# A change to a kernel

A Trainium2 kernel in raw Bass. Each change is traced through the code before it is run; then its result is given, and at the end why.

## The inputs

The reference program's inputs, by name, type and shape:

~~~text
x: float32 [16, 64, 128]
ctx_1024: float32 [16, 64, 128]
mask_BxS2_ik0: int32 [16, 64]
L0_xattn_w_q: float32 [128, 128]
L0_xattn_w_kv: float32 [128, 256]
L0_xattn_w_proj: float32 [128, 128]
L0_xattn_b_proj: float32 [128]
L0_xattn_g_x: float32 [128]
L0_xattn_b_x: float32 [128]
L0_xattn_g_kv: float32 [128]
L0_xattn_b_kv: float32 [128]
L0_ffn_Wq: float32 [16, 128, 64]
L0_ffn_Wk: float32 [16, 128, 64]
L0_ffn_Wv: float32 [16, 8, 128, 64]
L0_ffn_Wo: float32 [16, 8, 64, 128]
L0_ffn_Wsel_v: float32 [16, 8, 128]
L0_ffn_Wsel_o: float32 [16, 8, 128]
L0_ffn_ln1_g: float32 [128]
L0_ffn_ln1_b: float32 [128]
L0_ffn_ln2_g: float32 [128]
L0_ffn_ln2_b: float32 [128]
L0_ffn_W1: float32 [128, 512]
L0_ffn_b1: float32 [512]
L0_ffn_W2: float32 [512, 128]
L0_ffn_b2: float32 [128]
~~~

## The kernel

This version passes the check below. Parts that the changes do not touch are left out, as marked.

~~~python
from contextlib import ExitStack
import numpy as np
import concourse.bass as bass
from concourse import mybir
F32 = mybir.dt.float32
F32R = mybir.dt.float32r
BF16 = mybir.dt.bfloat16
I32 = mybir.dt.int32
ALU = mybir.AluOpType
ACT = mybir.ActivationFunctionType
AX_X = mybir.AxisListType.X
P = 128
BATCH, SEQ, DIM = 16, 64, 128
TILES = BATCH * SEQ // P
XH, XD = 16, 8
H, HD, E = 16, 64, 8
# ... lines 17 to 23 left out
QUADS = H // 4
SPLITS = 3
# ... lines 26 to 32 stand in the diff
def constants():
    c = np.zeros((P, C_END), np.float32)
    c[:, C_ID:C_ID + P] = np.eye(P)
    own = np.arange(P)[:, None] // XD % 4 == np.arange(4)[None]
    c[:, C_BLK:C_BLK + 4] = own * np.float32(XD ** -0.5)
# ... lines 38 to 53 left out
        part = (fill.view(np.uint32) & 0xFFFF0000).view(np.float32)
# ... lines 55 to 60 left out
    def __init__(self, sem, per, first=0):
        self.sem, self.per, self.first = sem, per, first
    def at(self, i, k=None):
        return i * self.per + (self.per if k is None else k) + self.first
class QuarterCount:
    def __init__(self, shared, last, per):
        self.shared, self.last, self.per = shared, last, per
    def of(self, n):
        return self.last if n == QUARTERS - 1 else self.shared
    def at(self, n, k=None):
        before = 0 if n == QUARTERS - 1 else n * self.per
        return self.of(n), before + (self.per if k is None else k)
class Room:
    def __init__(self, hat, nT, kT, v, qd, p, mx, att, rc, o, oT, X, X0, X1):
        self.hat, self.nT, self.kT, self.v, self.qd, self.p, self.mx = hat, nT, kT, v, qd, p, mx
        self.att, self.rc, self.o, self.oT, self.X, self.X0, self.X1 = att, rc, o, oT, X, X0, X1
# ... lines 77 to 97 left out
def build(nc, x, ctx_in, mask, w_x, Wq, Wk, Wv, Wo, Wsel, W1, W2, const_params, const_sel, const_fill, const_idb,
          out):
    st = ExitStack()
    with st:
        def sb(name, shape, dt=F32):
            return st.enter_context(nc.sbuf_tensor(name, shape, dt))
        def sem(name, per=1, first=0):
            return Count(st.enter_context(nc.semaphore(name)), per, first)
        def quarter_sem(name, per=1):
            shared, last = (st.enter_context(nc.semaphore(name + end)) for end in ("", "_last"))
# ... lines 108 to 114 left out
        identb = sb("identb", [P, P], BF16)
# ... lines 116 to 123 left out
        COL = {n: cols[:, k:k + 1] for k, n in enumerate(
# ... lines 125 to 130 left out
        x_all = sb("x_all", [P, TILES, DIM])
        c_all = sb("c_all", [P, TILES, DIM])
        src_all, x2_all = c_all, x_all
# ... lines 134 to 136 left out
        goT_all = sb("goT_all", [P, QUADS, TILES * P], BF16)
        x_bn = sb("x_bn", [P, 2, TILES, 6])
        x_mv = sb("x_mv", [P, 2, TILES, 2])
        x_ve = sb("x_ve", [P, 2, TILES])
        x_r = sb("x_r", [P, 2, TILES])
# ... lines 142 to 154 left out
        f_mv = sb("f_mv", [P, 2])
        f_ve = sb("f_ve", [P, 2])
        x2_s = sb("x2_s", [P, DIM])
        src_s = sb("src_s", [P, DIM])
        srcT_next = sb("srcT_next", [P, P])
        gate_next = sb("gate_next", [P, 2, H, E])
# ... lines 161 to 163 left out
        sg = sb("sg", [P, 2 * H, E])
        lg_e = sb("lg_e", [P, 2 * H, E])
        top = sb("top", [P, 2, 2 * H])
        eq = sb("eq", [P, 2 * H, E])
        oh1 = sb("oh1", [P, 2 * H, E])
# ... lines 169 to 177 stand in the diff
        v = sb("v", [P, H, HD + 1])
        gy = sb("gy", [P, 4, E, HD])
        f_rc = sb("f_rc", [P, H])
# ... lines 181 to 183 left out
        with ExitStack() as phase_1:
            def sb_1(name, shape, dt=F32):
                return phase_1.enter_context(nc.sbuf_tensor(name, shape, dt))
            wv_hi = sb_1("wv_hi", [P, H, E * HD], F32R)
            wv_lo = sb_1("wv_lo", [P, H, E * HD], F32R)
            qk = sb_1("qk", [P, 2 * H, HD])
            kT = sb_1("kT", [P, HP, P])
            p_f = sb_1("p_f", [P, H, SEQ])
# ... lines 192 to 199 left out
        o_sb = x_p
# ... lines 201 to 205 left out
        ps = st.enter_context(nc.psum_tensor("ps", [P, 8, 512], F32))
        Y = [ps[:, 0, :], ps[:, 1, :]]
        A = ps[:, 2:4, :].rearrange("p a b -> p (a b)")
        T = ps[:, 4:6, :].rearrange("p a b -> p (a b)")
        X = ps[:, 6:8, :].rearrange("p a b -> p (a b)")
        X0, X1 = ps[:, 6, :], ps[:, 7, :]
# ... lines 212 to 214 left out
        beside_room = Room(
            hat=spare[:, 0:2 * P].rearrange("p (a d) -> p a d", a=2),
            nT=spare[:, 2 * P:4 * P].rearrange("p (a d) -> p a d", a=2),
            kT=spare[:, 4 * P:5 * P], oT=kT[:, 0, :], o=kT[:, 1, :].rearrange("p (h d) -> p h d", d=XD),
            qd=spare[:, 8 * P:12 * P].rearrange("p (b a h s) -> p b a h s", b=2, a=2, h=2),
            v=v[:, :, HD - XD:HD + 1], p=p_f, mx=f_mx, att=att, rc=f_rc,
# ... lines 221 to 226 stand in the diff
                 ["sel", "x", "ctx", "mask", "vec", "xw", "qk", "wsel", "ff", "idb"]}
# ... lines 228 to 230 left out
        set_dve, set_pool = sem("set_dve"), sem("set_pool")
# ... lines 232 to 250 stand in the diff
        STEPS = HP * E
# ... lines 252 to 282 left out
        def first(i):
            return isinstance(i, int) and i == 0
# ... lines 285 to 313 left out
            sp.dma_start(Wq_sb[:], Wq).then_inc(loads["qk"].sem, 16)
            sp.dma_start(Wk_sb[:], Wk).then_inc(loads["qk"].sem, 16)
# ... lines 316 to 332 left out
        def _(pe):
# ... lines 334 to 345 left out
            def x_scores(j, half):
# ... lines 347 to 351 left out
                def eight_heads(g0, g1):
                    for k in range(4):
                        pair, b = k // 2, k % 2
                        for g in (g0, g1):
                            at = SEQ * (2 * (2 * g + pair) + b)
                            mm = pe.matmul(r.X[:, at:at + SEQ],
                                           r.qd[32 * g:32 * g + 32, b, pair].rearrange("p h s -> p (h s)"),
                                           r.kT[32 * g:32 * g + 32, SEQ * b:SEQ * b + SEQ], start=False,
                                           stop=(g % 2 == 1 and k == 3), skip_group_check=True)
# ... lines 361 to 368 stand in the diff
                else:
                    pe.wait_ge(xs_sa.sem, xs_sa.at(j))
                    eight_heads(1, 3).then_inc(xs_s.sem, 1)
            def x_ptrans(j):
                r = at_room(j)
                pe.wait_ge(xs_e.sem, xs_e.at(j))
                for k in range(8):
                    mm = pe.transpose(r.X[:, P * k:P * k + P], r.p[:, 2 * k:2 * k + 2, :].rearrange(
# ... lines 377 to 398 left out
            def g_transpose(g):
                pe.wait_ge(fs_src.sem, fs_src.at(g))
                pe.transpose(X1[:, 3 * P:4 * P], src_s[:], ident).then_inc(g_tp.sem, 1)
            def g_logits(g):
                pe.wait_ge(g_srcT.sem, g_srcT.at(g))
                pe.matmul(X1[:, P:3 * P], srcT_next[:], wsel_sb[:], start=True, stop=True).then_inc(g_g.sem, 1)
            def f_project(i):
# ... lines 406 to 412 stand in the diff
                                       w[:, 8 * c:8 * c + 8, :].rearrange("p h s -> p (h s)"),
                                       start=True, stop=True)
                    mm.then_inc(done.sem, 1)
# ... lines 416 to 429 left out
            def f_turn(i, half, dst, done):
                pe.wait_ge(f_ra.sem, f_ra.at(i, 2 * half + 2))
                for k in range(8):
                    mm = pe.transpose(dst[:, P * k:P * k + P],
                                      qk[:, H * half + 2 * k:H * half + 2 * k + 2, :].rearrange(
                                          "p h s -> p (h s)"), ident)
                mm.then_inc(done.sem, 1)
# ... lines 437 to 442 stand in the diff
                    pe.wait_ge(f_otev.sem, f_otev.at(i, 0))
                f_turn(i, 1, T, f_kt)
            def f_scores(i, half):
# ... lines 446 to 448 left out
                for n in range(HP * half, HP * (half + 1)):
                    for a in range(2):
                        k, b = (n + HP * a) % H // 2, n % 2
                        rows, at = slice(HD * a, HD * a + HD), SEQ * (2 * k + b)
                        mm = pe.matmul(A[rows, at:at + SEQ], q_T[rows, k, SEQ * b:SEQ * b + SEQ],
                                       kT[rows, k, SEQ * b:SEQ * b + SEQ], start=True, stop=True)
                if half == 1:
                    mm.then_inc(f_s.sem, 1)
            def f_ptrans(i):
                pe.wait_ge(f_e.sem, f_e.at(i))
                for k in range(8):
# ... lines 460 to 473 stand in the diff
                    pe.wait_ge(f_att.sem, f_att.at(i))
                    pe.wait_ge(f_es.sem, f_es.at(i))
                    if not (isinstance(i, int) and i == TILES - 1):
                        pe.wait_ge(f_qkev.sem, f_qkev.at(i + 1))
                for n in range(H // 2 * half, H // 2 * (half + 1)):
                    for b in range(2):
                        h, rows = (n + H // 2 * b) % H, slice(SEQ * b, SEQ * b + SEQ)
                        mm = pe.matmul(ps[rows, 2 + h // 7, (HD + 1) * (h % 7):(HD + 1) * (h % 7 + 1)],
                                       att[rows, h, :], v[rows, h, :], start=True, stop=True)
                if half == 1:
# ... lines 484 to 489 stand in the diff
                mm.then_inc(f_ot.sem, 1)
            def tile(i, d, g, x):
                if not first(i):
# ... lines 493 to 505 left out
                if g is not None:
                    g_logits(g)
# ... lines 508 to 517 stand in the diff
                f_value(i, 7)
                if x is not None:
# ... lines 520 to 561 left out
            pe.wait_ge(loads["qk"].sem, 32)
# ... lines 563 to 635 left out
            def tail_second(n, k):
                pe.wait_ge(*t_relu.at(n, k + 1))
                mm = pe.matmul(tail_banks(n)[0], W2_sb[:, k, :], hT[k][:, columns(n)], start=(k == 0), stop=(k == 3))
# ... lines 639 to 651 left out
            def first_half(s):
                if s == 0:
                    d_values(last, 0)
                if s == 1:
# ... lines 656 to 667 stand in the diff
        def _(act):
            def x_norm(j):
                r = at_room(j)
                act.wait_ge(xs_tp.sem, xs_tp.at(j))
                act.activation(r.nT[:, 0, :], r.X0[:, 0:P], ACT.Identity, bias=COL["b_x"],
                               scale=COL["g_x"]).then_inc(xs_n.sem, 1)
                act.activation(r.nT[:, 1, :], r.X0[:, P:2 * P], ACT.Identity, bias=COL["b_kv"],
# ... lines 675 to 682 stand in the diff
                act.activation(r.att[:].rearrange("p h s -> p (h s)"), r.X, ACT.Copy).then_inc(xs_att.sem, 1)
            def x_ot_copy(j):
                r = at_room(j)
                act.wait_ge(xs_ot.sem, xs_ot.at(j))
                act.activation(r.oT[:], r.X1[:, 0:P], ACT.Copy).then_inc(xs_otc.sem, 1)
            def g_src(g):
                if not first(g):
                    act.wait_ge(f_low.sem, f_low.at(g, 0))
                act.wait_ge(g_tp.sem, g_tp.at(g))
                act.activation(srcT_next[:], X1[:, 3 * P:4 * P], ACT.Copy).then_inc(g_srcT.sem, 1)
            def g_logit(g):
# ... lines 694 to 699 stand in the diff
                    act.wait_ge(f_y.sem, f_y.at(i, 0))
                act.activation(srcT[:], srcT_next[:], ACT.Copy).then_inc(f_srcT.sem, 1)
                act.activation(srcT_hi[:], srcT_next[:], ACT.Copy).then_inc(f_srcT.sem, 1)
            def f_take_gates(i):
# ... lines 704 to 714 stand in the diff
            def f_q_copy(i):
                act.wait_ge(f_qt.sem, f_qt.at(i))
                act.activation(q_T[:].rearrange("p k s -> p (k s)"), A, ACT.Copy).then_inc(f_qb.sem, 1)
            def f_k_copy(i):
# ... lines 719 to 733 stand in the diff
                act.activation(oT_all[:, :, bass.ds(i * P, P)], T.rearrange("p (h t) -> p h t", h=HP),
                               ACT.Copy).then_inc(f_otev.sem, 1)
# ... lines 736 to 739 left out
            def tile(i, d, g, x):
                if not first(i):
                    f_take_src(i)
                    f_take_gates(i)
                    f_q_out(i)
# ... lines 745 to 759 stand in the diff
                f_exps(i)
                if isinstance(i, int) and i == TILES - 1:
# ... lines 762 to 769 left out
            def round_wv(lo, hi):
                for k in range(lo, hi):
                    act.wait_ge(ld_wv[k].sem, 16)
                    act.activation(wv_hi[:, 2 * k:2 * k + 2, :], wv_raw[:, 2 * k:2 * k + 2, :],
# ... lines 774 to 779 stand in the diff
            x_exp(1)
            round_wv(2, 5)
# ... lines 782 to 795 stand in the diff
            tile(TILES - 2, TILES - 3, TILES - 1, None)
            tile(TILES - 1, TILES - 2, None, None)
# ... lines 798 to 811 left out
            def tail_gain(n):
                act.wait_ge(*t_zt.at(n))
                act.activation(y1T[:, columns(n)], tail_banks(n)[0], ACT.Identity, bias=COL["ln1_b"],
                               scale=COL["ln1_g"]).then_inc(t_y1.of(n), 1)
            def tail_relu(n, k):
                act.wait_ge(*t_h.at(n, k + 1))
                act.activation(hT[k][:, columns(n)], tail_banks(n)[1][k % 2], ACT.Relu,
                               bias=b1_sb[:, k:k + 1]).then_inc(t_relu.of(n), 1)
            def tail(n, k):
                if k == 0:
                    tail_gain(n)
# ... lines 823 to 830 stand in the diff
            act.wait_ge(loads["ff"].sem, 16 * FF_LOADS)
# ... lines 832 to 838 left out
        def _(dve):
            def x_stats(lo, hi):
                for j in range(lo, hi):
                    dve.bn_stats(x_bn[:, 0, j, :], x_all[:, j, :]).then_inc(xs_bn.sem, 1)
                    dve.bn_stats(x_bn[:, 1, j, :], c_all[:, j, :]).then_inc(xs_bn.sem, 1)
                dve.wait_ge(xs_bn.sem, 2 * hi)
# ... lines 845 to 859 stand in the diff
                dve.wait_ge(xs_proj.sem, xs_proj.at(j))
                q = r.X0[:, 2 * P:3 * P].rearrange("p (b o s) -> p b o s", b=2, o=1)
                dve.tensor_tensor(r.qd[:].rearrange("p b a h s -> p b (a h) s"), q.broadcast_to([P, 2, 4, SEQ]),
# ... lines 863 to 878 stand in the diff
                o = r.X.rearrange("p (a n) -> p a n", a=2)[:, :, 0:8 * (XD + 1)].rearrange("p a (h d) -> p a h d", h=8)
                rc = r.rc[:].rearrange("p (a h) -> p a h", a=2)
                dve.reciprocal(rc, o[:, :, :, XD]).then_inc(xs_rc.sem, 1)
# ... lines 882 to 884 left out
            def x_end(j):
                r = at_room(j)
                dve.wait_ge(xs_b.sem, xs_b.at(j))
                dve.wait_ge(xs_pj.sem, xs_pj.at(j))
                dve.tensor_tensor(x2_s[:], r.X1[:, P:2 * P], x2_s[:], ALU.add).then_inc(xs_x2.sem, 1)
# ... lines 890 to 904 stand in the diff
                dve.tensor_tensor(srcT_lo[:], srcT_next[:], srcT_hi[:].bitcast(F32),
                                  ALU.subtract).then_inc(f_low.sem, 1)
            def wide(t):
                return t.unsqueeze(2).broadcast_to([P, 2 * H, E])
            def g_top2(g, start, end):
                rank = rank_t.unsqueeze(1).broadcast_to([P, 2 * H, E])
                def at(step):
                    turn = start <= step < end
# ... lines 913 to 940 stand in the diff
                dve.wait_ge(f_qkev.sem, f_qkev.at(i, half + 1))
# ... lines 942 to 959 stand in the diff
                dve.wait_ge(f_y.sem, f_y.at(i, h + 1))
# ... lines 961 to 995 stand in the diff
                f_rope(i, 0)
# ... lines 997 to 1010 stand in the diff
                    g_top2(g, 0, 2)
                f_gate_value(i, 6)
                f_gate_value(i, 7)
                if x is not None:
                    x_soft(x)
                f_gate_value(i, 8)
                if g is not None:
# ... lines 1018 to 1034 stand in the diff
                    x_divide(x)
                f_gate_value(i, 15)
            def wv_low(k):
                dve.wait_ge(wv_rounded.sem, k + 1)
                dve.tensor_tensor(wv_lo[:, 2 * k:2 * k + 2, :], wv_raw[:, 2 * k:2 * k + 2, :],
                                  wv_hi[:, 2 * k:2 * k + 2, :].bitcast(F32), ALU.subtract).then_inc(wv_split_dve.sem, 1)
            dve.wait_ge(loads["x"].sem, 16)
            dve.wait_ge(loads["ctx"].sem, 16)
            x_stats(0, HEAD_TILES)
# ... lines 1044 to 1052 stand in the diff
            x_blocks(0)
            x_blocks(1)
            x_stats(HEAD_TILES, TILES)
# ... lines 1056 to 1062 left out
            x_end(0)
            x_src(0)
# ... lines 1065 to 1075 stand in the diff
            tile(TILES - 2, TILES - 3, TILES - 1, None)
            tile(TILES - 1, TILES - 2, None, None)
# ... lines 1078 to 1118 left out
            def tail(n, k):
# ... lines 1120 to 1127 left out
                elif k == 4:
                    tail_gain(n)
# ... lines 1130 to 1137 stand in the diff
                for s in range(STEPS):
                    dve.wait_ge(p_bc.sem, p_bc.at(hf, s + 1))
# ... lines 1140 to 1146 left out
                    dve.tensor_tensor(g_ring[s % RING], BC[s % 3],
                                      oT_all[:, s // E, hf * HTOK:(hf + 1) * HTOK], ALU.mult).then_inc(p_gm.sem, 1)
# ... lines 1149 to 1154 stand in the diff
            dve.tensor_copy(z2_t, src_all[:, HT:2 * HT, :]).then_inc(p_res.sem, 1)
            tail_bias()
# ... lines 1157 to 1159 left out
        def _(pool):
            def x_rstd(n, lo, hi):
# ... lines 1162 to 1167 left out
                pool.tensor_tensor(ve, var, eps, ALU.add).then_inc(xs_r.sem, 1)
                for k, (dst, a, b, op) in enumerate((
                        (r, ve, power, ALU.pow), (ve[:, 0], var[:, 0], r[:, 0], ALU.mult),
                        (ve[:, 0], ve[:, 0], r[:, 0], ALU.mult), (ve[:, 0], ve[:, 0], eps[:, 0], ALU.add),
# ... lines 1172 to 1177 stand in the diff
                pool.wait_ge(fs_r.sem, fs_r.at(j, 1))
                pool.tensor_tensor(f_ve[:, 1:2], f_ve[:, 0:1], powers[:, 0:1], ALU.pow).then_inc(fs_r.sem, 1)
            def g_gates(g):
                pool.wait_ge(g_top.sem, g_top.at(g))
# ... lines 1182 to 1193 left out
            def f_expert_sum(i, pair):
# ... lines 1195 to 1202 left out
                pool.tensor_tensor(v[:, 2 * pair:2 * pair + 2, 0:HD], g[:, :, 0, :], g[:, :, 1, :],
                                   ALU.add).then_inc(f_es.sem, 1)
            def tile(i, d, g, x):
                if g is not None:
# ... lines 1207 to 1212 stand in the diff
                    f_expert_sum(i, pair)
            pool.memset(powers[:], -0.5)
            pool.memset(eps_t[:], EPS)
            pool.memset(x_v[:], 1.0)
            pool.memset(v[:], 1.0)
# ... lines 1218 to 1224 stand in the diff
                                   wv_hi[:, 2 * k:2 * k + 2, :].bitcast(F32), ALU.subtract).then_inc(wv_split.sem, 1)
# ... lines 1226 to 1282 left out
~~~

## The check

Each version is built for the chip and then run in the instruction-level simulator with its race detector on. The run must end, and the outputs must be finite and agree with the reference within bounds. A version can fail by a data race, a semaphore race, a deadlock, NaN or inf, wrong values, a read of memory that it has not written, or a refusal by the build. The simulator fills memory that was never written with NaN and refuses most reads of bytes that still belong to an earlier tile.

## Change 1, to the kernel above

~~~diff
--- before.py
+++ after.py
@@ -26,7 +26,6 @@
 RING = 6
 EPS = 1e-5
 FILL = 1e9
-BIG = 1e30
 C_ID, C_BLK, C_COS, C_SIN, C_RANK, C_END = 0, 128, 132, 164, 196, 204
 C_COLS, C_ROWS = C_END, C_END + 16
 C_ALL = C_ROWS + 3 * DIM
@@ -169,9 +168,9 @@
         oh2 = sb("oh2", [P, 2 * H, E])
         l2 = lg_e
         kk = sb("kk", [P, 2 * H])
-        gate = sb("gate", [P, 2, H, E])
+        gate = sb("gate", [P, 2, 2, H, E])
         go3 = sb("go3", [P, QUADS, 4, 4, E], BF16)
-        go_r = sb("go_r", [P, H, E])
+        go_n = sb("go_n", [P, H, E])
         q_T = sb("q_T", [P, HP, P])
         f_mx = sb("f_mx", [P, H])
         att = sb("att", [P, H, SEQ])
@@ -221,6 +220,14 @@
             X=ps[:, 0:2, :].rearrange("p a b -> p (a b)"), X0=ps[:, 0, :], X1=ps[:, 1, :])
         def x_o_bank(r, h):
             return (r.X0, r.X1)[h // 8]
+        go_quads = go_n[:].rearrange("p (q h) e -> p q h e", q=QUADS)
+        def go_part(k):
+            return go3[:, :, :, k, :]
+        def o_banks():
+            return (ps[:, 2:4, 0:7 * (HD + 1)].rearrange("p a (h d) -> p a h d", h=7),
+                    ps[:, 4, 0:2 * (HD + 1)].rearrange("p (h d) -> p h d", h=2))
+        def gt_bank(i):
+            return (ps[:, 2, 0:2 * P] if i == TILES - 1 else X1[:, P:3 * P]).bitcast(BF16)
         def at_room(j):
             return beside_room if isinstance(j, int) and j == 1 else room
         loads = {n: sem("ld_" + n) for n in
@@ -232,19 +239,20 @@
         HEAD_TILES = 2
         xs_bn, xs_mv, xs_r, xs_hat = sem("xs_bn"), sem("xs_mv"), sem("xs_r", 7), sem("xs_hat", 2)
         xs_tp, xs_n, xs_proj = sem("xs_tp"), sem("xs_n", 2), sem("xs_proj")
-        xs_qk, xs_sa, xs_s = sem("xs_qk", 3), sem("xs_sa"), sem("xs_s")
-        xs_mx, xs_sub, xs_e, xs_pt = sem("xs_mx"), sem("xs_sub"), sem("xs_e"), sem("xs_pt")
+        xs_qk, xs_cv, xs_sa, xs_s = sem("xs_qk", 2), sem("xs_cv"), sem("xs_sa"), sem("xs_s")
+        xs_mx, xs_e, xs_pt = sem("xs_mx"), sem("xs_e"), sem("xs_pt")
         xs_att, xs_pv, xs_rc, xs_o = sem("xs_att"), sem("xs_pv"), sem("xs_rc"), sem("xs_o")
         xs_ot, xs_otc, xs_pj, xs_x2 = sem("xs_ot"), sem("xs_otc"), sem("xs_pj"), sem("xs_x2")
-        xs_b = sem("xs_b")
-        fs_bn, fs_mv, fs_r, fs_src = sem("fs_bn"), sem("fs_mv"), sem("fs_r", 2), sem("fs_src", 2)
-        g_tp, g_srcT, g_g, g_lg, g_top = sem("g_tp"), sem("g_srcT"), sem("g_g"), sem("g_lg"), sem("g_top", 11)
-        g_sig, g_gate = sem("g_sig", 2), sem("g_gate", 2)
+        xs_b, xs_keep = sem("xs_b"), sem("xs_keep")
+        fs_bn, fs_mv, fs_r, fs_src = sem("fs_bn"), sem("fs_mv"), sem("fs_r", 2), sem("fs_src")
+        fs_keep = sem("fs_keep")
+        g_tp, g_srcT, g_g, g_lg, g_top = sem("g_tp"), sem("g_srcT"), sem("g_g"), sem("g_lg"), sem("g_top", 12)
+        g_one, g_sig, g_gate = sem("g_one"), sem("g_sig"), sem("g_gate", 2)
         f_srcT, f_gate, f_q, f_k, f_qkev = sem("f_srcT", 2), sem("f_gate"), sem("f_q"), sem("f_k"), sem("f_qkev", 2)
         f_low = sem("f_low")
-        f_go, f_gt, f_got, f_rot, f_ra = sem("f_go", 4), sem("f_gt"), sem("f_got"), sem("f_rot", 4), sem("f_ra", 4)
+        f_go, f_gt, f_got, f_rot, f_ra = sem("f_go", 5), sem("f_gt"), sem("f_got"), sem("f_rot", 4), sem("f_ra", 4)
         f_qt, f_kt, f_qb, f_kb = sem("f_qt"), sem("f_kt"), sem("f_qb"), sem("f_kb")
-        f_s, f_m, f_sub, f_e = sem("f_s"), sem("f_m"), sem("f_sub"), sem("f_e")
+        f_s, f_m, f_e = sem("f_s"), sem("f_m"), sem("f_e")
         f_pt, f_att, f_pv, f_rcs = sem("f_pt"), sem("f_att"), sem("f_pv"), sem("f_rcs", 2)
         f_on, f_ot, f_otev = sem("f_on", 2), sem("f_ot"), sem("f_otev")
         f_y, f_vg, f_es = sem("f_y", H), sem("f_vg", H), sem("f_es", 3 * H // 2)
@@ -361,8 +369,11 @@
                     return mm
                 if half == 0:
                     pe.wait_ge(xs_qk.sem, xs_qk.at(j))
-                    if not (isinstance(j, int) and j < 2):
-                        pe.wait_ge(f_got.sem, f_got.at(j - 2))
+                    pe.wait_ge(xs_cv.sem, xs_cv.at(j))
+                    if j >= 2:
+                        pe.wait_ge(g_lg.sem, g_lg.at(j - 1))
+                    if j >= 3:
+                        pe.wait_ge(f_got.sem, f_got.at(j - 3))
                     fill(0)
                     fill(1)
                     eight_heads(0, 2).then_inc(xs_sa.sem, 1)
@@ -406,7 +417,7 @@
                 pe.wait_ge(f_srcT.sem, f_srcT.at(i, 1))
                 if not first(i):
                     pe.wait_ge(f_att.sem, f_att.at(i, 0))
-                    pe.wait_ge(f_sub.sem, f_sub.at(i, 0))
+                    pe.wait_ge(f_e.sem, f_e.at(i, 0))
                 for w, dst, done in ((Wq_sb, T, f_q), (Wk_sb, A, f_k)):
                     for c in range(2):
                         mm = pe.matmul(dst[:, 512 * c:512 * c + 512], srcT[:],
@@ -437,6 +448,7 @@
             def f_qtrans(i):
                 if not first(i):
                     pe.wait_ge(f_on.sem, f_on.at(i, 0))
+                    pe.wait_ge(f_rcs.sem, f_rcs.at(i, 0))
                 f_turn(i, 0, A, f_qt)
             def f_ktrans(i):
                 if not first(i):
@@ -460,14 +472,15 @@
                     mm = pe.transpose(T[:, P * k:P * k + P], p_f[:, 2 * k:2 * k + 2, :].rearrange(
                         "p h s -> p (h s)"), ident)
                 mm.then_inc(f_pt.sem, 1)
-            def f_gtrans(i):
+            def d_gtrans(i):
                 pe.wait_ge(f_go.sem, f_go.at(i))
-                if not (isinstance(i, int) and i == TILES - 1):
-                    pe.wait_ge(g_lg.sem, g_lg.at(i + 1))
-                x1 = X1.bitcast(BF16)
+                if i + 2 < TILES:
+                    pe.wait_ge(g_lg.sem, g_lg.at(i + 2))
+                if i == TILES - 1:
+                    pe.wait_ge(f_on.sem, f_on.at(i))
                 for q in range(QUADS):
-                    mm = pe.transpose(x1[:, P * (q + 2):P * (q + 3)],
-                                      go3[:, q].rearrange("p h s e -> p (h s e)"), identb[:])
+                    mm = pe.transpose(gt_bank(i)[:, P * q:P * q + P], go3[:, q].rearrange("p h s e -> p (h s e)"),
+                                      identb[:])
                 mm.then_inc(f_gt.sem, 1)
             def d_values(i, half):
                 if half == 0:
@@ -484,6 +497,7 @@
                     mm.then_inc(f_pv.sem, 1)
             def d_otrans(i):
                 pe.wait_ge(f_on.sem, f_on.at(i))
+                pe.wait_ge(f_rcs.sem, f_rcs.at(i))
                 for k in range(HP):
                     mm = pe.transpose(T[:, P * k:P * k + P],
                                       o_sb[:, 2 * k:2 * k + 2, :].rearrange("p h s -> p (h s)"), ident)
@@ -508,10 +522,10 @@
                 f_value(i, 4)
                 if x is not None:
                     x_project(x)
-                f_gtrans(i)
                 f_value(i, 5)
                 if d is not None:
                     d_otrans(d)
+                    d_gtrans(d)
                 if x is not None:
                     x_scores(x, 0)
                 f_value(i, 6)
@@ -656,12 +670,15 @@
                     d_values(last, 1)
                 if s == 7:
                     d_otrans(last)
+                if s == 12:
+                    d_gtrans(last)
             last = TILES - 1
-            pe.wait_ge(f_got.sem, f_got.at(last))
+            pe.wait_ge(f_got.sem, f_got.at(last - 1))
             pe.wait_ge(loads["sel"].sem, 16)
             experts(0, first_half)
             pe.wait_ge(loads["ff"].sem, 16 * FF_LOADS)
             pe.wait_ge(f_otev.sem, f_otev.at(last))
+            pe.wait_ge(f_got.sem, f_got.at(last))
             experts(1, lambda s: early_tails(s, (1, 7, 14, 15, 16, 17, 18, 19, 20, 21, 24), tail))
             late_tails(11, tail)
         @block.scalar
@@ -675,8 +692,21 @@
                                scale=COL["g_kv"]).then_inc(xs_n.sem, 1)
             def x_exp(j):
                 r = at_room(j)
-                act.wait_ge(xs_sub.sem, xs_sub.at(j))
-                act.activation(r.p[:], r.p[:], ACT.Exp).then_inc(xs_e.sem, 1)
+                act.wait_ge(xs_mx.sem, xs_mx.at(j))
+                for h in range(XH):
+                    e = act.activation(r.p[:, h, :], r.X[:, SEQ * h:SEQ * h + SEQ], ACT.Exp, bias=r.mx[:, h:h + 1])
+                e.then_inc(xs_e.sem, 1)
+            def x_value_copy(j):
+                r = at_room(j)
+                act.wait_ge(xs_proj.sem, xs_proj.at(j))
+                act.activation(r.v[:, :, 0:XD], r.X0[:, 0:P].rearrange("p (h d) -> p h d", d=XD),
+                               ACT.Copy).then_inc(xs_cv.sem, 1)
+            def x_keep(j):
+                act.wait_ge(xs_x2.sem, xs_x2.at(j))
+                act.activation(x2_all[:, j, :], x2_s[:], ACT.Copy).then_inc(xs_keep.sem, 1)
+            def src_keep(j):
+                act.wait_ge(fs_src.sem, fs_src.at(j))
+                act.activation(src_all[:, j, :], src_s[:], ACT.Copy).then_inc(fs_keep.sem, 1)
             def x_att_copy(j):
                 r = at_room(j)
                 act.wait_ge(xs_pt.sem, xs_pt.at(j))
@@ -694,6 +724,9 @@
                 act.wait_ge(g_g.sem, g_g.at(g))
                 act.activation(lg_e[:].rearrange("p h e -> p (h e)"), X1[:, P:3 * P], ACT.Exp,
                                scale=-1.0).then_inc(g_lg.sem, 1)
+            def g_plus_one(g):
+                act.wait_ge(g_lg.sem, g_lg.at(g))
+                act.activation(lg_e[:], lg_e[:], ACT.Copy, bias=1.0).then_inc(g_one.sem, 1)
             def f_take_src(i):
                 act.wait_ge(g_srcT.sem, g_srcT.at(i))
                 if not first(i):
@@ -704,11 +737,13 @@
                 act.wait_ge(g_gate.sem, g_gate.at(i))
                 if not first(i):
                     act.wait_ge(f_vg.sem, f_vg.at(i, 0))
-                    act.wait_ge(f_go.sem, f_go.at(i, 0))
-                act.activation(gate[:], gate_next[:], ACT.Copy).then_inc(f_gate.sem, 1)
+                if i >= 2:
+                    act.wait_ge(f_go.sem, f_go.at(i - 2))
+                act.activation(gate[:, i % 2], gate_next[:], ACT.Copy).then_inc(f_gate.sem, 1)
             def f_q_out(i):
                 act.wait_ge(f_q.sem, f_q.at(i))
-                act.activation(qk[:, 0:H, :].rearrange("p h s -> p (h s)"), T, ACT.Copy).then_inc(f_qkev.sem, 1)
+                act.activation(qk[:, 0:H, :].rearrange("p h s -> p (h s)"), T, ACT.Copy,
+                               scale=float(HD) ** -0.5).then_inc(f_qkev.sem, 1)
             def f_k_out(i):
                 act.wait_ge(f_k.sem, f_k.at(i))
                 act.activation(qk[:, H:2 * H, :].rearrange("p h s -> p (h s)"), A, ACT.Copy).then_inc(f_qkev.sem, 1)
@@ -719,15 +754,30 @@
                 act.wait_ge(f_kt.sem, f_kt.at(i))
                 act.activation(kT[:].rearrange("p k s -> p (k s)"), T, ACT.Copy).then_inc(f_kb.sem, 1)
             def f_exps(i):
-                act.wait_ge(f_sub.sem, f_sub.at(i))
-                act.activation(p_f[:], p_f[:], ACT.Exp, scale=float(HD) ** -0.5).then_inc(f_e.sem, 1)
+                act.wait_ge(f_m.sem, f_m.at(i))
+                for h in range(H):
+                    e = act.activation(p_f[:, h, :], A[:, SEQ * h:SEQ * h + SEQ], ACT.Exp, bias=f_mx[:, h:h + 1])
+                e.then_inc(f_e.sem, 1)
             def f_att_copy(i):
                 act.wait_ge(f_pt.sem, f_pt.at(i))
                 act.activation(att[:].rearrange("p h s -> p (h s)"), T, ACT.Copy).then_inc(f_att.sem, 1)
-            def f_gt_copy(i):
+            def d_o_out(i):
+                act.wait_ge(f_pv.sem, f_pv.at(i))
+                wide_o, last_o = o_banks()
+                act.activation(o_sb[:, 0:14, :].rearrange("p (a h) d -> p a h d", a=2), wide_o[:, :, :, 0:HD],
+                               ACT.Copy).then_inc(f_on.sem, 1)
+                act.activation(o_sb[:, 14:16, :], last_o[:, :, 0:HD], ACT.Copy).then_inc(f_on.sem, 1)
+            def d_go_hi(i):
+                act.wait_ge(f_go.sem, f_go.at(i, 1))
+                if i > 0:
+                    act.wait_ge(f_gt.sem, f_gt.at(i, 0))
+                act.activation(go_part(0), go_quads, ACT.Copy).then_inc(f_go.sem, 1)
+            def d_go_mid(i):
+                act.wait_ge(f_go.sem, f_go.at(i, 3))
+                act.activation(go_part(1), go_quads, ACT.Copy).then_inc(f_go.sem, 1)
+            def d_gt_copy(i):
                 act.wait_ge(f_gt.sem, f_gt.at(i))
-                act.activation(goT_all[:, :, bass.ds(i * P, P)],
-                               X1.bitcast(BF16)[:, 2 * P:(QUADS + 2) * P].rearrange("p (q t) -> p q t", q=QUADS),
+                act.activation(goT_all[:, :, P * i:P * i + P], gt_bank(i).rearrange("p (q t) -> p q t", q=QUADS),
                                ACT.Copy).then_inc(f_got.sem, 1)
             def d_ot_copy(i):
                 act.wait_ge(f_ot.sem, f_ot.at(i))
@@ -745,15 +795,27 @@
                     f_k_out(i)
                 if x is not None:
                     x_norm(x)
+                if g is not None and not first(i):
+                    x_keep(g)
                 if g is not None:
                     g_src(g)
+                if d is not None:
+                    d_o_out(d)
+                if g is not None:
                     g_logit(g)
-                f_gt_copy(i)
+                if x is not None:
+                    x_value_copy(x)
+                if g is not None:
+                    g_plus_one(g)
+                    src_keep(g)
                 if d is not None:
+                    d_go_hi(d)
                     d_ot_copy(d)
+                    d_go_mid(d)
+                    d_gt_copy(d)
+                if x is not None:
+                    x_exp(x)
                 f_q_copy(i)
-                if x is not None:
-                    x_exp(x)
                 f_k_copy(i)
                 if x is not None:
                     x_att_copy(x)
@@ -774,6 +836,8 @@
                                    ACT.Copy).then_inc(wv_rounded.sem, 1)
             x_norm(0)
             x_norm(1)
+            x_value_copy(0)
+            x_value_copy(1)
             x_exp(0)
             x_att_copy(0)
             round_wv(0, 2)
@@ -782,14 +846,18 @@
             x_ot_copy(0)
             x_att_copy(1)
             round_wv(5, 6)
+            x_keep(0)
             g_src(0)
+            src_keep(0)
             f_take_src(0)
             g_logit(0)
+            g_plus_one(0)
             round_wv(6, 8)
             f_q_out(0)
             f_k_out(0)
             x_ot_copy(1)
             f_take_gates(0)
+            x_keep(1)
             tile(0, None, 1, 2)
             for i in range(1, TILES - 2):
                 tile(i, i - 1, i + 1, i + 2)
@@ -823,8 +891,16 @@
                 else:
                     tail_relu(n, k - 1)
             def first_half(s):
+                if s == 2:
+                    d_o_out(TILES - 1)
+                if s == 5:
+                    d_go_hi(TILES - 1)
+                if s == 8:
+                    d_go_mid(TILES - 1)
                 if s == 11:
                     d_ot_copy(TILES - 1)
+                if s == 15:
+                    d_gt_copy(TILES - 1)
                 if s in (8, 16, 21, 28):
                     round_wo(4 + (8, 16, 21, 28).index(s))
             experts(0, first_half)
@@ -845,15 +921,10 @@
                 for j in range(lo, hi):
                     for k in range(2):
                         dve.bn_aggr(x_mv[:, k, j, :], x_bn[:, k, j, :]).then_inc(xs_mv.sem, 1)
-            def x_center(j):
-                r = at_room(j)
-                dve.tensor_scalar(r.hat[:, 0, :], x_all[:, j, :], x_mv[:, 0, j, 0:1], x_r[:, 0, bass.ds(j, 1)],
-                                  ALU.subtract, ALU.mult).then_inc(xs_hat.sem, 1)
-                dve.tensor_scalar(r.hat[:, 1, :], c_all[:, j, :], x_mv[:, 1, j, 0:1], x_r[:, 1, bass.ds(j, 1)],
-                                  ALU.subtract, ALU.mult).then_inc(xs_hat.sem, 1)
             def x_bias(j):
                 if not first(j):
                     dve.wait_ge(fs_src.sem, fs_src.at(j, 0))
+                    dve.wait_ge(xs_keep.sem, xs_keep.at(j, 0))
                 dve.tensor_tensor(x2_s[:], x_all[:, j, :], rows[:, 0, :], ALU.add).then_inc(xs_b.sem, 1)
             def x_blocks(j):
                 r = at_room(j)
@@ -863,16 +934,11 @@
                                   head_block.rearrange("p (o h q) -> p o h q", o=1, q=1).broadcast_to([P, 2, 4, SEQ]),
                                   ALU.mult).then_inc(xs_qk.sem, 1)
                 dve.tensor_tensor(r.kT[:], r.X0[:, 3 * P:4 * P], keep_k[:, j, :], ALU.mult).then_inc(xs_qk.sem, 1)
-                dve.tensor_scalar(r.v[:, :, 0:XD], r.X0[:, 0:P].rearrange("p (h d) -> p h d", d=XD), 1.0, None,
-                                  ALU.mult).then_inc(xs_qk.sem, 1)
             def x_soft(j):
                 r = at_room(j)
                 dve.wait_ge(xs_s.sem, xs_s.at(j))
                 s = r.X.rearrange("p (h s) -> p h s", h=XH)
-                dve.tensor_reduce(r.mx[:], s, AX_X, ALU.max).then_inc(xs_mx.sem, 1)
-                dve.wait_ge(xs_mx.sem, xs_mx.at(j))
-                dve.tensor_tensor(r.p[:], s, r.mx[:].unsqueeze(2).broadcast_to([P, XH, SEQ]),
-                                  ALU.subtract).then_inc(xs_sub.sem, 1)
+                dve.tensor_reduce(r.mx[:], s, AX_X, ALU.max, negate=True).then_inc(xs_mx.sem, 1)
             def x_divide(j):
                 r = at_room(j)
                 dve.wait_ge(xs_pv.sem, xs_pv.at(j))
@@ -890,15 +956,13 @@
                 dve.wait_ge(xs_x2.sem, xs_x2.at(j))
                 dve.bn_stats(f_bn[:], x2_s[:]).then_inc(fs_bn.sem, 1)
                 dve.wait_ge(fs_bn.sem, fs_bn.at(j))
-                dve.tensor_scalar(x2_all[:, j, :], x2_s[:], 1.0, None, ALU.mult)
                 dve.bn_aggr(f_mv[:], f_bn[:]).then_inc(fs_mv.sem, 1)
             def x_src(j):
                 dve.wait_ge(fs_r.sem, fs_r.at(j))
-                if not (isinstance(j, int) and j == 0):
+                if j > 0:
                     dve.wait_ge(g_tp.sem, g_tp.at(j, 0))
+                    dve.wait_ge(fs_keep.sem, fs_keep.at(j, 0))
                 dve.tensor_scalar(src_s[:], x2_s[:], f_mv[:, 0:1], f_ve[:, 1:2],
-                                  ALU.subtract, ALU.mult).then_inc(fs_src.sem, 1)
-                dve.tensor_scalar(src_all[:, j, :], x2_s[:], f_mv[:, 0:1], f_ve[:, 1:2],
                                   ALU.subtract, ALU.mult).then_inc(fs_src.sem, 1)
             def f_low_part(i):
                 dve.wait_ge(f_srcT.sem, f_srcT.at(i))
@@ -913,28 +977,27 @@
                     if turn and step >= 3:
                         dve.wait_ge(g_top.sem, g_top.at(g, step - 2))
                     return turn
-                if at(0):
-                    dve.wait_ge(g_lg.sem, g_lg.at(g))
-                    dve.tensor_scalar(lg_e[:], lg_e[:], 1.0, None, ALU.add).then_inc(g_sig.sem, 1)
                 if at(1):
-                    dve.wait_ge(g_sig.sem, g_sig.at(g, 1))
+                    dve.wait_ge(g_one.sem, g_one.at(g))
                     dve.reciprocal(sg[:], lg_e[:]).then_inc(g_sig.sem, 1)
                 if at(2):
                     dve.wait_ge(g_sig.sem, g_sig.at(g))
                     dve.tensor_reduce(top[:, 0, :], sg[:], AX_X, ALU.max).then_inc(g_top.sem, 1)
                 for k, values, one_hot in ((0, sg, oh1), (1, l2, oh2)):
-                    if at(6 * k + 3):
-                        dve.tensor_tensor(eq[:], values[:], wide(top[:, k, :]), ALU.is_equal).then_inc(g_top.sem, 1)
-                    if at(6 * k + 4):
+                    k *= 7
+                    if at(k + 3):
+                        dve.tensor_tensor(eq[:], values[:], wide(top[:, k // 7, :]), ALU.is_equal).then_inc(g_top.sem, 1)
+                    if at(k + 4):
                         dve.tensor_tensor(eq[:], eq[:], rank, ALU.mult).then_inc(g_top.sem, 1)
-                    if at(6 * k + 5):
+                    if at(k + 5):
                         dve.tensor_reduce(kk[:], eq[:], AX_X, ALU.max).then_inc(g_top.sem, 1)
-                    if at(6 * k + 6):
+                    if at(k + 6):
                         dve.tensor_tensor(one_hot[:], eq[:], wide(kk[:]), ALU.is_equal).then_inc(g_top.sem, 1)
                     if k == 0 and at(7):
-                        dve.scalar_tensor_tensor(out=l2[:], in0=oh1[:], scalar=-BIG, in1=sg[:], op0=ALU.mult,
-                                                 op1=ALU.add).then_inc(g_top.sem, 1)
+                        dve.tensor_tensor(l2[:], sg[:], oh1[:], ALU.subtract).then_inc(g_top.sem, 1)
                     if k == 0 and at(8):
+                        dve.tensor_tensor(l2[:], l2[:], oh1[:], ALU.subtract).then_inc(g_top.sem, 1)
+                    if k == 0 and at(9):
                         dve.tensor_reduce(top[:, 1, :], l2[:], AX_X, ALU.max).then_inc(g_top.sem, 1)
             def f_rope(i, half):
                 part = qk[:, H * half:H * half + H, 0:NROT]
@@ -942,18 +1005,6 @@
                 for dst, table in ((rot_c, cos_t), (rot_s, sin_t)):
                     dve.tensor_tensor(dst[:, H * half:H * half + H, :], part,
                                       table.unsqueeze(1).broadcast_to([P, H, NROT]), ALU.mult).then_inc(f_rot.sem, 1)
-            def f_split(i):
-                go = gate[:, 1].rearrange("p (q h) e -> p q h e", q=QUADS)
-                r = go_r[:].rearrange("p (q h) e -> p q h e", q=QUADS)
-                part = [go3[:, :, :, s, :] for s in range(3)]
-                dve.wait_ge(f_gate.sem, f_gate.at(i))
-                dve.tensor_copy(part[0], go).then_inc(f_go.sem, 1)
-                dve.wait_ge(f_go.sem, f_go.at(i, 1))
-                dve.tensor_tensor(r, go, part[0], ALU.subtract).then_inc(f_go.sem, 1)
-                dve.wait_ge(f_go.sem, f_go.at(i, 2))
-                dve.tensor_copy(part[1], r).then_inc(f_go.sem, 1)
-                dve.wait_ge(f_go.sem, f_go.at(i, 3))
-                dve.tensor_tensor(part[2], r, part[1], ALU.subtract).then_inc(f_go.sem, 1)
             def f_gate_value(i, h):
                 if h == 0:
                     dve.wait_ge(f_gate.sem, f_gate.at(i))
@@ -961,35 +1012,32 @@
                 if h % 2 == 0 and (h >= 4 or not first(i)):
                     dve.wait_ge(f_es.sem, f_es.at(i, 3 * (h // 2 - 1)))
                 dve.tensor_tensor(gy[:, h % 4], Y[h % 2].rearrange("p (e n) -> p e n", e=E),
-                                  gate[:, 0, h, :].unsqueeze(2).broadcast_to([P, E, HD]),
+                                  gate[:, i % 2, 0, h, :].unsqueeze(2).broadcast_to([P, E, HD]),
                                   ALU.mult).then_inc(f_vg.sem, 1)
             def f_soft(i):
                 dve.wait_ge(f_s.sem, f_s.at(i))
                 s = A.rearrange("p (h s) -> p h s", h=H)
-                dve.tensor_reduce(f_mx[:], s, AX_X, ALU.max).then_inc(f_m.sem, 1)
-                dve.wait_ge(f_m.sem, f_m.at(i))
-                dve.tensor_tensor(p_f[:], s, f_mx[:].unsqueeze(2).broadcast_to([P, H, SEQ]),
-                                  ALU.subtract).then_inc(f_sub.sem, 1)
+                dve.tensor_reduce(f_mx[:], s, AX_X, ALU.max, negate=True).then_inc(f_m.sem, 1)
             def d_divide(i):
                 dve.wait_ge(f_pv.sem, f_pv.at(i))
-                wide_o = ps[:, 2:4, 0:7 * (HD + 1)].rearrange("p a (h d) -> p a h d", h=7)
-                last_o = ps[:, 4, 0:2 * (HD + 1)].rearrange("p (h d) -> p h d", h=2)
+                wide_o, last_o = o_banks()
                 dve.reciprocal(f_rc[:, 0:14].rearrange("p (a h) -> p a h", a=2),
                                wide_o[:, :, :, HD]).then_inc(f_rcs.sem, 1)
                 dve.reciprocal(f_rc[:, 14:16], last_o[:, :, HD]).then_inc(f_rcs.sem, 1)
                 dve.wait_ge(f_rcs.sem, f_rcs.at(i))
-                dve.tensor_tensor(o_sb[:, 0:14, :].rearrange("p (a h) d -> p a h d", a=2), wide_o[:, :, :, 0:HD],
-                                  f_rc[:, 0:14].rearrange("p (a h q) -> p a h q", a=2, q=1).broadcast_to([P, 2, 7, HD]),
-                                  ALU.mult).then_inc(f_on.sem, 1)
-                dve.tensor_tensor(o_sb[:, 14:16, :], last_o[:, :, 0:HD],
-                                  f_rc[:, 14:16].unsqueeze(2).broadcast_to([P, 2, HD]), ALU.mult).then_inc(f_on.sem, 1)
+                dve.tensor_tensor(go_n[:], gate[:, i % 2, 1], f_rc[:].unsqueeze(2).broadcast_to([P, H, E]),
+                                  ALU.mult).then_inc(f_go.sem, 1)
+            def d_go_rest(i):
+                dve.wait_ge(f_go.sem, f_go.at(i, 2))
+                dve.tensor_tensor(go_quads, go_quads, go_part(0), ALU.subtract).then_inc(f_go.sem, 1)
+            def d_go_low(i):
+                dve.wait_ge(f_go.sem, f_go.at(i, 4))
+                dve.tensor_tensor(go_part(2), go_quads, go_part(1), ALU.subtract).then_inc(f_go.sem, 1)
             def tile(i, d, g, x):
                 if not first(i):
                     f_low_part(i)
                 if g is not None and not first(i):
                     x_end(g)
-                if x is not None:
-                    x_center(x)
                 if g is not None:
                     x_src(g)
                 f_gate_value(i, 0)
@@ -997,14 +1045,17 @@
                 f_gate_value(i, 1)
                 f_rope(i, 1)
                 f_gate_value(i, 2)
-                f_split(i)
                 f_gate_value(i, 3)
                 if d is not None:
                     d_divide(d)
                 if x is not None:
                     x_blocks(x)
                 f_gate_value(i, 4)
+                if d is not None:
+                    d_go_rest(d)
                 f_gate_value(i, 5)
+                if d is not None:
+                    d_go_low(d)
                 if x is not None:
                     x_bias(x)
                 if g is not None:
@@ -1018,17 +1069,17 @@
                     g_top2(g, 2, 6)
                 f_gate_value(i, 9)
                 if g is not None:
-                    g_top2(g, 6, 8)
+                    g_top2(g, 6, 9)
                 f_gate_value(i, 10)
                 if g is not None:
-                    g_top2(g, 8, 10)
+                    g_top2(g, 9, 11)
                 f_gate_value(i, 11)
                 f_soft(i)
                 if g is not None:
-                    g_top2(g, 10, 12)
+                    g_top2(g, 11, 13)
                 f_gate_value(i, 12)
                 if g is not None:
-                    g_top2(g, 12, 13)
+                    g_top2(g, 13, 14)
                 f_gate_value(i, 13)
                 f_gate_value(i, 14)
                 if x is not None:
@@ -1044,9 +1095,6 @@
             dve.wait_ge(loads["mask"].sem, 16)
             dve.tensor_scalar(keep_k[:], mask_k, 0.0, None, ALU.not_equal).then_inc(set_dve.sem, 1)
             dve.tensor_scalar(masked[:], mask_k, 0.0, None, ALU.is_equal).then_inc(set_dve.sem, 1)
-            dve.wait_ge(xs_r.sem, xs_r.at(0))
-            x_center(0)
-            x_center(1)
             dve.wait_ge(loads["vec"].sem, 16 * VEC_LOADS)
             dve.wait_ge(set_dve.sem, 2)
             dve.wait_ge(set_pool.sem, 1)
@@ -1065,11 +1113,10 @@
             x_bias(1)
             wv_low(3)
             f_low_part(0)
-            g_top2(0, 0, 13)
+            g_top2(0, 0, 14)
             wv_low(7)
             x_divide(1)
             x_end(1)
-            dve.wait_ge(xs_r.sem, xs_r.at(1))
             tile(0, None, 1, 2)
             for i in range(1, TILES - 2):
                 tile(i, i - 1, i + 1, i + 2)
@@ -1130,8 +1177,12 @@
                 else:
                     tail_end(n)
             def first_half(s):
+                if s == 2:
+                    d_divide(TILES - 1)
                 if s == 6:
-                    d_divide(TILES - 1)
+                    d_go_rest(TILES - 1)
+                if s == 9:
+                    d_go_low(TILES - 1)
                 if s in (2, 11, 17, 22, 29, 37):
                     wo_low(2 + (2, 11, 17, 22, 29, 37).index(s))
             def experts(hf, beside):
@@ -1149,6 +1200,8 @@
                     beside(s)
             for k in range(2):
                 wo_low(k)
+            dve.wait_ge(fs_keep.sem, fs_keep.at(TILES - 1))
+            dve.wait_ge(xs_keep.sem, xs_keep.at(TILES - 1))
             dve.tensor_copy(z2_t, src_all[:, 0:HT, :]).then_inc(p_res.sem, 1)
             dve.wait_ge(f_es.sem, f_es.at(TILES - 1))
             experts(0, first_half)
@@ -1172,6 +1225,15 @@
                         (ve[:, 0], ve[:, 0], power[:, 0], ALU.pow), (r[:, 0], ve[:, 0], r[:, 0], ALU.mult))):
                     pool.wait_ge(xs_r.sem, xs_r.at(n, k + 1))
                     pool.tensor_tensor(dst, a, b, op).then_inc(xs_r.sem, 1)
+            def x_center(j):
+                r = at_room(j)
+                pool.wait_ge(xs_r.sem, xs_r.at(0 if j < HEAD_TILES else 1))
+                if j >= HEAD_TILES + 1:
+                    pool.wait_ge(xs_tp.sem, xs_tp.at(j, 0))
+                pool.tensor_scalar(r.hat[:, 0, :], x_all[:, j, :], x_mv[:, 0, j, 0:1], x_r[:, 0, j:j + 1],
+                                   ALU.subtract, ALU.mult).then_inc(xs_hat.sem, 1)
+                pool.tensor_scalar(r.hat[:, 1, :], c_all[:, j, :], x_mv[:, 1, j, 0:1], x_r[:, 1, j:j + 1],
+                                   ALU.subtract, ALU.mult).then_inc(xs_hat.sem, 1)
             def f_rstd(j):
                 pool.wait_ge(fs_mv.sem, fs_mv.at(j))
                 pool.tensor_tensor(f_ve[:, 0:1], f_mv[:, 1:2], eps_t[:, 0:1], ALU.add).then_inc(fs_r.sem, 1)
@@ -1207,6 +1269,8 @@
                     f_rstd(g)
                 f_rot_add(i, 0)
                 f_rot_add(i, 1)
+                if x is not None and x + 1 < TILES:
+                    x_center(x + 1)
                 for pair in range(H // 2):
                     if pair == 6 and g is not None:
                         g_gates(g)
@@ -1218,7 +1282,10 @@
             pool.memset(go3[:], 0.0).then_inc(set_pool.sem, 1)
             pool.wait_ge(set_pool.sem, 1)
             x_rstd(0, 0, HEAD_TILES)
+            x_center(0)
+            x_center(1)
             x_rstd(1, HEAD_TILES, TILES)
+            x_center(2)
             def wv_low(k):
                 pool.wait_ge(wv_rounded.sem, k + 1)
                 pool.tensor_tensor(wv_lo[:, 2 * k:2 * k + 2, :], wv_raw[:, 2 * k:2 * k + 2, :],
~~~

### Trace

1. Hunks in order.
   - `BIG` goes; `gate` becomes `[P,2,2,H,E]`, and `go_r` becomes `go_n`.
   - New helpers are `go_quads`, `go_part`, `o_banks` (banks 2 to 4) and `gt_bank` (X1, or bank 2 for the last tile).
   - Semaphores: `xs_sub`, `f_sub` go; `xs_cv`, `xs_keep`, `fs_keep`, `g_one` come. `xs_qk` 2, `fs_src` 1, `g_top` 12, `g_sig` 1, `f_go` 5.
   - PE: new waits in `x_scores`, `f_project`, `f_qtrans`, `d_otrans`; `f_gtrans` becomes `d_gtrans`, one tile later.
   - ACT: exps straight from PSUM with a bias, the value copy, keeps, `d_o_out`, go splits.
   - DVE: negated maxima, new top-2 step, `d_divide` writes `go_n`.
   - Pool: takes `x_center`.

2. Counts of `g_top`. Steps 2 to 13 each increment once: 2, 3, 4, 5, 6, 7, 8, 9, 10, 11, 12, 13, which is 12. Step n waits for n-2, so step 10 waits for 8 (steps 2 to 9) and step 13 for 11. With `k *= 7`, `top[:, k // 7, :]` picks 0 and 1. The calls cover 0-2, 2-6, 6-9, 9-11, 11-13, 13-14 with no gap. `g_sig` is incremented only by the reciprocal. The counts agree.

3. Is the second maximum still right without `BIG`? `sg` is a sigmoid between 0 and 1; subtracting `oh1` twice sends the winner to at most -1 and leaves the others bit for bit. The second winner is therefore the same.

4. Softmax. `negate=True` is taken to give -max, so `Exp` with `bias=f_mx[:, h:h + 1]` gives exp(s - max). The factor 1/8 moved into `f_q_out`, an exact power of two, and rope is linear. The scores read by both the maximum and the exp are already scaled, so the two agree. The bias is a `[P,1]` pointer, which the Trainium skill's ScalarE page allows. Only the sixteenth activation increments; the PSUM page calls the ScalarE queue strict FIFO, and the increment marks the last one of that queue.

5. Are `A`, `p_f` and `f_mx` reused safely? `f_project(i)` now waits `f_e.at(i, 0)`, so exps of tile i-1 have left A. ACT itself waited `f_pt` in `f_att_copy` before the next `f_exps`. `f_soft(i)` needs `f_s(i)`, behind that `f_project`, so `f_mx` is free.

6. Normalisation moves from o to the gates. o is unnormalised, `go_n = gate * f_rc` per token and head, and the experts' product is `BC * oT_all`; the factor lands once. The split: hi = bf16(go_n) by ACT (count 2), go_n -= hi (3), mid (4), low (5). Waits are 1, 2, 3, 4 in that order, and `d_gtrans` waits 5. For the next tile, `d_go_hi` waits `f_gt.at(i, 0)` before overwriting `go3`; part 2 follows transitively through count 4. `go_n` is rewritten by DVE after its own `d_go_low` waited count 4, so both ACT reads are over.

7. `gate` slots. Tile i writes slot i % 2 after `f_go.at(i - 2)` and `f_vg.at(i, 0)`. Tile 2 needs `f_go` 5, reached in tile 1, where d = 0. No cycle.

8. `o_sb = x_p`, so `d_o_out` writes the bytes `x_exp` writes. In ACT order `x_att_copy(x-1)` waited `xs_pt`, then `d_o_out`, then `d_ot_copy` waits `f_ot`, then `x_exp(x)`. Each overwrite follows the PE read of the old data.

9. Bank 7. In tile i, g = i+1, d = i-1, x = i+2. `d_gtrans(d)` waits `g_lg.at(d + 2)`, which is g. `x_scores(x, 0)` waits `g_lg.at(x - 1)` = g and `f_got.at(x - 3)` = d. For tile 0, x = 2: no `f_got` is needed and `g_lg.at(1)` is. Width: 2P fp32 are 512 bf16, four transposes of 128. In tile 7, d = 6 uses X1 after ACT's in-order copy of 5. The last one uses bank 2 behind `f_on` and `f_go`, the latter after the reciprocals.

10. Deadlock in a middle tile. ACT runs `g_src`, `d_o_out`, `g_logit`, `x_value_copy` (`xs_proj`, PE after value 4), `d_go_hi`, `d_ot_copy` (PE after value 5), `d_go_mid`, `d_gt_copy`. DVE blocks in `d_go_rest` after gate value 4 until `d_go_hi`; PE's values 4 and 5 need earlier gate values only. PE blocks in `d_gtrans` until `d_go_low`, which follows gate value 5; that needs value 5, issued already. `d_go_low` needs `d_go_mid`, which needs `d_otrans`, ahead of `d_gtrans`. It runs through. In `first_half`, DVE 2, 6, 9 and PE 7, 12 keep the same order, and so do ACT steps 2, 5, 8, 11, 15 except that `d_go_mid` comes ahead of `d_ot_copy`; the experts' PE loop is left out.

11. Keeps. `x_bias(j)` waits `xs_keep` j; `x_bias(1)` needs `x_keep(0)`, placed in the ACT prologue before `g_src(0)`. Its wait `xs_x2` is met by `x_end(0)`, ahead of `x_bias(1)`. `x_keep(1)` waits `x_end(1)`, which needs `x_ot_copy(1)`, earlier on ACT. `x_src(j)` waits `fs_keep.at(j, 0)`. The final reader waits both totals.

12. `x_center` on Pool. Tile 2 has no `xs_tp` wait, though it overwrites `room.hat`. It waits `xs_r.at(1)`, 14, which needs `x_stats(HEAD_TILES, TILES)`, placed on DVE after `x_blocks(0)`, hence after tile 0's projection and transpose. Tile 3 waits `xs_tp` 3. `room.hat`'s own allocation is left out. Pool's operands are all SBUF.

13. `x_v` and its ones. The memset precedes Pool's `set_pool` wait and `x_center(0)`, from which `xs_proj(0)` follows; the ACT write is ordered. `xs_cv` is waited by `x_scores`.

14. Do two engines now read one bank together? `d_o_out` (ACT) and `d_divide` (DVE) both wait only `f_pv` and read banks 2 to 4; `x_value_copy` and `x_blocks` both wait only `xs_proj` and read X0. The Trainium skill's PSUM page says such reads collide on silicon, reads against reads included. No write is among them, so no value depends on order; whether the check's detector counts two reads is not shown. This stays open as the main risk.

15. Weighing. Counts, buffers and waits close; space grows by 1 KiB for `gate`. The riskiest new write, `d_gtrans` into X1, is closed by `pe.wait_ge(g_lg.sem, g_lg.at(i + 2))` and `f_got.at(j - 3)`. The unordered paired PSUM reads of step 14 are the one possible fault, as B. The forecast is a pass, with that reservation.

Verdict before the run: it passes the check (chance of passing: 68 in 100).

### Result

The version failed with a data race.

~~~text
PsumBankConflict: PSUM bank conflict (core 0): Activation READ(ps) and the earlier DVE READ(ps) both use PSUM bank 6, partitions 0-31, and nothing orders them: the earlier instruction is DVE instruction #12 and engine Activation is only synchronized with DVE instructions through #8.
Prior Instruction I-4109 : DVE TensorTensor out=[dt.float32@x_kT_set:[[128, 128], [1, 128]]] in=[dt.float32@ps_set+3456:[[4096, 128], [1, 128]], dt.bfloat16@keep_k_set:[[1024, 128], [1, 128]]] op=AluOpType.mult  update:S[xs_qk]++1
Current Instruction I-3112 : ACT Activation wait:S[xs_proj]>=1 out=[dt.float32@x_v_set:[[144, 128], [9, 16], [1, 8]]] in=[dt.float32@ps_set+3072:[[4096, 128], [1, 128]], 0, 1, 0] func=ActivationFunctionType.Copy  update:S[xs_cv]++1
~~~

## Trying a fix

Step 14 found this fault. `x_value_copy` (I-3112) waits only `xs_proj` and reads bank 6 beside the `kT` multiply of `x_blocks` (I-4109). A repair must order both its pairs, so ACT also waits for DVE's reads: `xs_qk` there, `f_rcs` in `d_o_out`.

~~~diff
--- before.py
+++ after.py
@@ -700,4 +700,5 @@
                 r = at_room(j)
                 act.wait_ge(xs_proj.sem, xs_proj.at(j))
+                act.wait_ge(xs_qk.sem, xs_qk.at(j))
                 act.activation(r.v[:, :, 0:XD], r.X0[:, 0:P].rearrange("p (h d) -> p h d", d=XD),
                                ACT.Copy).then_inc(xs_cv.sem, 1)
@@ -764,4 +765,5 @@
             def d_o_out(i):
                 act.wait_ge(f_pv.sem, f_pv.at(i))
+                act.wait_ge(f_rcs.sem, f_rcs.at(i))
                 wide_o, last_o = o_banks()
                 act.activation(o_sb[:, 0:14, :].rearrange("p (a h) d -> p a h d", a=2), wide_o[:, :, :, 0:HD],
~~~

`xs_qk` reaches its full count after both DVE reads of X0, and `f_rcs` after both reciprocals, so both read pairs become ordered. The new risk is a cycle: `d_divide` and `x_blocks` need gate values 0 to 3 and PE work fed by earlier ACT instructions, so none appears in the printed lines. The left-out expert loops and a hidden fault elsewhere remain the doubt. Chance of passing: 80 in 100.

The patched version passed the check.

The run confirms that the patched version builds and passes with both read pairs ordered; it was not run on a chip. The patch cures the fault and keeps the value copy and `d_o_out` on ACT. It also fixes one order for each pair: ACT's reads now always come after DVE's, where either engine could read first before. The older waits on `xs_proj` and `f_pv` are now implied by the added ones. No run tested the `f_rcs` hunk alone, so its need is not proven by a run.

## Why change 1 failed

The deciding rule is in the message and on the Trainium skill's PSUM page: two engines on one bank and quadrant collide, reads against reads included, disjoint columns included. Before the change, DVE's own `x_blocks` made both reads. A chip would be harmed whenever the two reads overlap in time: the page reports `PSUM_COLLISION`, status 1004 and mostly wrong data for colliding readers. This kernel was not run on a chip.

The trace in hindsight. Step 14 found the exact pair: "`x_value_copy` and `x_blocks` both wait only `xs_proj` and read X0". It then stopped at "whether the check's detector counts two reads is not shown" and added that "no value depends on order".

The second is false by the very page it cites, where colliding readers get wrong elements. The first is true of the check as printed, which lists a data race and does not mention PSUM banks, but the rule on that page already made the pair a fault. Step 15 then ranked an unordered pair, present on every tile, below a pass.

Step 14 also named a second pair: `d_o_out` and the reciprocals of `d_divide` on banks 2 to 4. The message does not name it, and the run stopped earlier, so whether it would be reported was not tested; it likely would be. In the patched version `act.wait_ge(f_rcs.sem, f_rcs.at(i))` puts `d_o_out` after both reciprocals, DVE's only reads there in `d_divide`.

To carry over. When a change moves one of several PSUM reads from VectorE to ScalarE, check that a semaphore orders the two engines on that bank and quadrant, even if both only read and their columns are disjoint. A shared wait on the PE producer does not do it.
